# A change to a kernel

A Trainium2 kernel in Tile for eight cores. Each change is traced through the code before it is run; then its result is given, and at the end why.

## The inputs

From the reference program:

~~~python
kernel_name = 'mk_sandwich_d1_jaxref_r4_da72ca'
_drawn_inputs = setup_float32
def setup_float32(seed: int=0):
    np.random.seed(seed)
    _w = jnp.asarray
    def _L0_attn_setup():
        import jax, jax.numpy as jnp
        import numpy as np
        DIM = 256
        DIM_HEAD = 64
        HEADS = DIM // DIM_HEAD
        B, N = (2, 512)
        LN_EPS = 1e-05
        RMS_EPS = 1e-08
        def _rmsnorm(x, gamma):
            d = x.shape[-1]
            norm = jnp.linalg.norm(x, axis=-1, keepdims=True) * d ** (-0.5)
            return x / jnp.maximum(norm, RMS_EPS) * gamma
        def _layernorm(x, gamma, beta):
            mu = jnp.mean(x, axis=-1, keepdims=True)
            var = jnp.var(x, axis=-1, keepdims=True)
            return (x - mu) * jax.lax.rsqrt(var + LN_EPS) * gamma + beta
        key = jax.random.key(0)
        ks = jax.random.split(key, 8)
        s = DIM ** (-0.5)
        return {'x': jax.random.normal(ks[0], (B, N, DIM), dtype=jnp.float32), 'ln_gamma': jnp.ones((DIM,), jnp.float32), 'ln_beta': jnp.zeros((DIM,), jnp.float32), 'q_gamma': jnp.ones((DIM_HEAD,), jnp.float32), 'k_gamma': jnp.ones((DIM_HEAD,), jnp.float32), 'w_q': jax.random.normal(ks[1], (DIM, DIM), jnp.float32) * s, 'w_k': jax.random.normal(ks[2], (DIM, DIM), jnp.float32) * s, 'w_v': jax.random.normal(ks[3], (DIM, DIM), jnp.float32) * s, 'w_o': jax.random.normal(ks[4], (DIM, DIM), jnp.float32) * s, 'b_o': jnp.zeros((DIM,), jnp.float32)}
    _L0_attn_in = _L0_attn_setup()
    def _L0_ffn_setup():
        import jax, jax.numpy as jnp
        import numpy as np
        B, S, H, E = (2, 2048, 256, 8)
        SCALE = 0.5
        key = jax.random.key(0)
        k1, k2 = jax.random.split(key)
        x = jax.random.normal(k1, (B, S, H), dtype=jnp.float32)
        gate_w = jax.random.normal(k2, (E, H), dtype=jnp.float32) * 0.02
        coeff = SCALE * (1.0 + 0.05 * jnp.arange(E, dtype=jnp.float32))
        expert_w = coeff[:, None, None] * jnp.eye(H, dtype=jnp.float32)
        return {'x': x, 'gate_w': gate_w, 'expert_w': expert_w}
    _L0_ffn_in = _L0_ffn_setup()
    _d = {'L0_attn_x': _L0_attn_in['x'], 'L0_attn_ln_gamma': _L0_attn_in['ln_gamma'], 'L0_attn_ln_beta': _L0_attn_in['ln_beta'], 'L0_attn_q_gamma': _L0_attn_in['q_gamma'], 'L0_attn_k_gamma': _L0_attn_in['k_gamma'], 'L0_attn_w_q': _L0_attn_in['w_q'], 'L0_attn_w_k': _L0_attn_in['w_k'], 'L0_attn_w_v': _L0_attn_in['w_v'], 'L0_attn_w_o': _L0_attn_in['w_o'], 'L0_attn_b_o': _L0_attn_in['b_o'], 'L0_ffn_gate_w': _L0_ffn_in['gate_w'], 'L0_ffn_expert_w': _L0_ffn_in['expert_w']}
    _x0 = _d['L0_attn_x']
    _d['L0_attn_x'] = jax.random.normal(jax.random.fold_in(jax.random.key(0), 1), (2, 2048, 256), dtype=_x0.dtype)
    del _x0
    return _d
def setup_float32(seed=0):
    import zlib
    import numpy as np
    out = dict(_drawn_inputs(seed))
    spreads = {'L0_attn_ln_gamma': (1.0, 0.2),
     'L0_attn_ln_beta': (0.0, 0.1),
     'L0_attn_q_gamma': (1.0, 0.2),
     'L0_attn_k_gamma': (1.0, 0.2),
     'L0_attn_b_o': (0.0, 0.1)}
    factors = {}
    for name, (base, spread) in spreads.items():
        noise = np.random.default_rng([zlib.crc32(name.encode()), seed]).standard_normal(out[name].shape)
        drawn = base * np.exp(spread * noise) if base else spread * noise
        out[name] = jnp.asarray(drawn.astype(out[name].dtype))
    for name, factor in factors.items():
        out[name] = (out[name] * factor).astype(out[name].dtype)
    return out
def setup_inputs():
    return {k: jnp.asarray(v).astype(jnp.bfloat16) for k, v in setup_float32(0).items()}
~~~

## The kernel

This version passes the check below. Parts that the changes do not touch are left out, as marked.

~~~python
import numpy as np
from concourse import mybir
import concourse.bass as bass
from concourse.libnrt import (
    PhysicalAddress,
    get_dma_mask_from_physical,
    logical_to_physical_core_id,
)
F32 = mybir.dt.float32
BF = mybir.dt.bfloat16
U32 = mybir.dt.uint32
AF = mybir.ActivationFunctionType
ALU = mybir.AluOpType
POOL = mybir.EngineType.Pool
SP = mybir.EngineType.SP
P = 128
EPS = 1e-5
NT = 4
NH = 4
DH = 64
VW = NH * (DH + 1)
NE = 8
TAIL = ((3, "P1"), (1, "E0"), (2, "8o"), (3, "P2"), (2, "8a"), (1, "E5"), (0, "F1"), (2, "P7"), (3, "P3"), (2, "8b"),
        (3, "P4"), (0, "F2"), (1, "E7"), (3, "P5"), (0, "F3"), (2, "E1"), (3, "P6"), (1, "F1"), (2, "E7"), (3, "8o"), (1, "F2"),
        (3, "8a"), (1, "F3"), (2, "F1"), (3, "P7"), (2, "F2"), (3, "8b"), (2, "F3"), (3, "E7"), (3, "F1"), (3, "F2"), (3, "F3"))
SMAX = 60.0
def input_shard_spec():
    return {"L0_attn_x": ("core_a", ("core_b", "hbm"), None)}
def _engines(ps, pd, taken, want):
    free = get_dma_mask_from_physical(ps, pd) & ~taken
    mine = [e for e in range(16) if free >> e & 1][:want]
    assert len(mine) == want
    return sum(1 << e for e in mine)
def _constants():
    import ml_dtypes
    gsel = np.zeros((8, 4, P))
    for j in range(4):
        for hh in range(2):
            gsel[2 * j + hh, j, hh * 64:(hh + 1) * 64] = 1.0
    b = ml_dtypes.bfloat16
    return np.eye(P).astype(b), gsel.reshape(8, -1).astype(b)
def kernel(tc, ins, outs):
    nc = tc.nc
# ... lines 44 to 46 left out
    with ExitStack() as es:
        sb = es.enter_context(tc.tile_pool(name="sb", bufs=1))
        wk = es.enter_context(tc.tile_pool(name="wk", bufs=2))
        ps = es.enter_context(tc.tile_pool(name="ps", bufs=1, space=bass.MemoryType.PSUM))
        KW = 2 * 256
        VC = 2 * VW
        def kvtile(name):
            return sb.tile([P, KW + VC], BF, name=name)
        def kview(t):
            return t[:, 0:KW].rearrange("p (m k) -> p m k", m=2)
        def vview(t):
            return t[:, KW:KW + VC].rearrange("p (t h d) -> p t h d", t=2, h=NH)
        own = [kvtile(f"own{c}") for c in range(2)]
        remote = [[kvtile(f"rem{c}{i}") for i in range(3)] for c in range(2)]
        G = [sb.tile([P, 8, 256], BF, name=f"G{i}") for i in range(NT)]
        G2 = sb.tile([P, 8, NT, 256], BF, name="Gx")
        x_sb = sb.tile([P, NT, 256], BF, name="x_sb")
        wqkv = sb.tile([P, 3, 2, 256], BF, name="wqkv")
        ident_t = sb.tile([P, P], BF, name="ident")
        ident = ident_t[:]
        gsel = sb.tile([P, 4, P], BF, name="gsel")
        sel = sb.tile([P, 4, P], BF, name="sel")
        e0_t = sb.tile([P, P], BF, name="e0")
        e0 = e0_t[:]
        iota = sb.tile([P, NE, P], BF, name="iota")
        gb = sb.tile([4, P], BF, name="gb")
        gbf = sb.tile([P, 4], F32, name="gbf")
        qkg = sb.tile([8, 2, DH], BF, name="qkg")
        wo = sb.tile([P, 2, 256], BF, name="wo")
        gw = sb.tile([P, 256], BF, name="gw")
        bo = sb.tile([P, 256], BF, name="bo")
        ew = sb.tile([P, NE, 2, 256], BF, name="ew")
        eps2 = sb.tile([P, 1], F32, name="eps2")
        eps1 = sb.tile([P, 1], F32, name="eps1")
        rn = sb.tile([P, 512], BF, name="rn")
        mhalf = sb.tile([P, 4], F32, name="mhalf")
        cen = sb.tile([P, 2, 256], BF, name="cen")
        xc = sb.tile([P, NT, 256], F32, name="xc")
# ... lines 85 to 88 left out
        def wview(n):
            return ins[n].rearrange("(o p) i -> p o i", p=P)
# ... lines 91 to 134 left out
        wu = ps.tile([P, 512], F32, name="wu", tag="m", bufs=3)
        def warm(n, tag):
            w_ = ps.tile([P, 512], F32, name="wu", tag=tag, bufs=3 if tag == "m" else 1)
            for _ in range(n):
                nc.tensor.matmul(w_[:], lhsT=ident, rhs=sel[:].rearrange("p j c -> p (j c)"), start=True, stop=True)
        for _ in range(9):
            nc.tensor.matmul(wu[:], lhsT=rn[:, 0:128], rhs=rn[:], start=True, stop=True)
        def mtile(dt=F32):
            n = 512 if dt == F32 else 1024
            return ps.tile([P, n], dt, name="m", tag="m", bufs=3)
        z = sb.tile([P, NT, 256], BF, name="z")
        xnT = sb.tile([P, 2, 512], BF, name="xnT")
        qT = sb.tile([P, 2, 512], BF, name="qT")
        wqkT = sb.tile([P, 2, 512], BF, name="wqkT")
        wvT = sb.tile([P, 2, 256], BF, name="wvT")
        mv = sb.tile([P, NT, 2], F32, name="mv")
        lv = sb.tile([P, NT], F32, name="lv")
        rs = sb.tile([P, NT], F32, name="rs")
        nc.vector.memset(cen[:], -1.0 / 256)
        def stats01(c):
            for t in (2 * c, 2 * c + 1):
                st = wk.tile([P, 6], F32, name="st")
                nc.vector.bn_stats(st[:], x_sb[:, t, :])
                nc.vector.bn_aggr(mv[:, t, :], st[:])
        def rstd0(c):
            s = slice(2 * c, 2 * c + 2)
            nc.scalar.activation(lv[:, s], mv[:, s, 1], AF.Ln, scale=1.0 + EPS, bias=eps2[:])
            nc.scalar.activation(rs[:, s], lv[:, s], AF.Exp, scale=-0.5)
        def zmul(c):
            for t in (2 * c, 2 * c + 1):
                nc.vector.tensor_scalar(z[:, t, :], x_sb[:, t, :], mv[:, t, 0:1], rs[:, t:t + 1],
                                        op0=ALU.subtract, op1=ALU.mult)
        def ztrans(c):
            tp = [mtile(BF) for _ in range(2)]
            for i in range(2):
                for d in range(2):
                    nc.tensor.transpose(tp[i][:, d * 128:(d + 1) * 128],
                                        z[:, 2 * c + d, i * 128:(i + 1) * 128], ident)
            return tp
        def chunk(c):
            return slice(c * 256, (c + 1) * 256)
        def proj1(c, w):
            o = ps.tile([P, 2, 256], F32, name="proj", tag="m" if w else "O", bufs=3 if w else 1)
            for j in range(2):
                for i in range(2):
                    nc.tensor.matmul(o[:, j, :], lhsT=wqkT[:, i, (2 * w + j) * 128:(2 * w + j + 1) * 128],
                                     rhs=xnT[:, i, chunk(c)], start=(i == 0), stop=(i == 1))
            return o
        def vproj(c):
            vv = mtile()
            for d in range(2):
                for i in range(2):
                    nc.tensor.matmul(vv[:, d * 256:(d + 1) * 256],
                                     lhsT=xnT[:, i, (2 * c + d) * 128:(2 * c + d + 1) * 128], rhs=wvT[:, i, :],
                                     start=(i == 0), stop=(i == 1))
            return vv
        def vevac(c, vv, eng):
            o = vview(own[c])[:, :, :, 0:DH]
            i_ = vv[:].rearrange("p (t h d) -> p t h d", t=2, h=NH)
            if eng == "act":
                nc.scalar.copy(o, i_)
            else:
                nc.vector.tensor_copy(o, i_)
        def selmm(sq):
            ss = mtile()
            for n, j in enumerate((2, 3, 0, 1)):
                nc.tensor.matmul(ss[:, 0:256], lhsT=sel[:, j, :], rhs=sq[:, j, :], start=(n == 0), stop=(n == 3))
            return ss
        def clamp(ss):
            sc = wk.tile([8, 256], F32, name="sc")
            nc.vector.tensor_scalar(sc[:], ss[0:8, 0:256], 64.0 * 1e-16, None, op0=ALU.max)
            return sc
        def rnorm(c, sc):
            ls = wk.tile([8, 256], F32, name="ls")
            nc.scalar.activation(ls[:], sc[:], AF.Ln)
            nc.scalar.activation(rn[0:8, chunk(c)], ls[:], AF.Exp, scale=-0.5)
        def gselmm(c):
            rep = ps.tile([P, 4, 256], F32, name="rep", tag="S", bufs=2)
            for j in (2, 3, 0, 1):
                nc.tensor.matmul(rep[:, j, :], lhsT=gsel[:, j, :], rhs=rn[:, chunk(c)], start=True, stop=True)
            return rep
        sqs, qks = {}, {}
        for c_ in range(2):
            sqs[c_] = wk.tile([P, 4, 256], BF, name="sq")
            qks[c_] = wk.tile([P, 4, 256], BF, name="qks")
        def square(c, w, o):
            nc.scalar.activation(sqs[c][:, 2 * w:2 * w + 2, :], o[:], AF.Square)
        def evac(c, w, o):
            nc.vector.tensor_copy(qks[c][:, 2 * w:2 * w + 2, :], o[:])
        def mults(c, qk, rep):
            nc.vector.tensor_tensor(kview(own[c]), qk[:, 2:4, :], rep[:, 2:4, :], op=ALU.mult)
            nc.vector.tensor_tensor(qT[:, :, chunk(c)], qk[:, 0:2, :], rep[:, 0:2, :], op=ALU.mult)
        def xnevac(c, tp):
            nc.scalar.activation(xnT[:, 0, chunk(c)], tp[0][:, 0:256], AF.Identity, scale=gbf[:, 0:1], bias=gbf[:, 2:3])
            nc.vector.tensor_scalar(xnT[:, 1, chunk(c)], tp[1][:, 0:256], gbf[:, 1:2], gbf[:, 3:4],
                                    op0=ALU.mult, op1=ALU.add)
        def wtrans(ws):
            pt = ps.tile([P, 2, 2, 128], BF, name="pt", tag="S" if ws < 2 else "O", bufs=2 if ws < 2 else 1)
            for i in range(2):
                for o in range(2):
                    nc.tensor.transpose(pt[:, i, o, :], wqkv[:, ws, o, i * 128:(i + 1) * 128], ident)
            return pt
        wT4 = wqkT[:].rearrange("p i (w c) -> p i w c", w=2)
        def fold(pt):
            return pt[:].rearrange("p i o k -> p i (o k)")
# ... lines 240 to 261 left out
        gq8 = sb.tile([8, DH], F32, name="gq8")
# ... lines 263 to 286 left out
        def exchange(c):
            src, dst = own[c], remote[c]
            for arm in tc.SwitchCoreId([POOL], n=256):
                lg = arm.logical
                base4 = lg - lg % 4
                me = lg % 4
                ps_ = int(arm) % 128
                def transfer(d, taken, want, sem):
                    pd = logical_to_physical_core_id(base4 + (me ^ d), arm.node_id_4, trn_type="TRN2")
                    pa = PhysicalAddress.from_phys(pd)
                    return bass.RemoteDMATransfer(
                        dma_engine_mask=_engines(ps_, pd, taken, want), srcs=[src[:]],
                        dsts=[bass.Dst(dst[d - 1][:], rid=pa.rid, pnc=pa.pnc, write_sem=sem.sem)])
                cc.remote_dma_fused([transfer(1, 0, 16, sem_kv[c][0])], local_sem=sem_kvs[c][0])
                cc.remote_dma_fused([transfer(2, 0xff00, 8, sem_kv[c][1]), transfer(3, 0x00ff, 8, sem_kv[c][1])],
                                    local_sem=sem_kvs[c][1])
            cc.wait_inc(sem_kv[c][0], 16, acquire=[dst[0][:]])
            cc.wait_inc(sem_kv[c][1], 16, acquire=[d[:] for d in dst[1:]])
# ... lines 305 to 311 left out
        for t, chunks in runs:
            left = sum(len(c) for u, c in runs if u == t) - seen.get(t, 0) - len(chunks)
            for n, kv in enumerate(chunks):
                end = None
                if n == len(chunks) - 1:
                    end = "final" if left == 0 else "add" if t in seen else "park"
                steps.append((t, kv, n == 0, end, t in seen))
            seen[t] = seen.get(t, 0) + len(chunks)
        oloc = [sb.tile([P, NH, DH + 1], F32, name=f"oloc{t}") for t in range(NT)]
        NS = len(steps)
        Sb, PPb, Ob = {}, {}, [None]
        def qk_mm(n):
            t, pair = steps[n][0:2]
            S = ps.tile([P, 2, 2, 2, 128], F32, name="S", tag="S", bufs=2)
            kt = kview(pair)
            for j in range(2):
                for m in range(2):
                    for r in range(2):
                        rows = slice(r * 64, (r + 1) * 64)
                        nc.tensor.matmul(S[:, r, j, m, :], lhsT=kt[rows, m, j * 128:(j + 1) * 128],
                                         rhs=qT[rows, m, t * 128:(t + 1) * 128], start=True, stop=True)
            Sb[n] = S
        def expo(n):
            pp = wk.tile([P, 2, 2, 2, 128], BF, name="pp", bufs=4)
            nc.scalar.activation(pp[:], Sb.pop(n)[:], AF.Exp)
            PPb[n] = pp
        def pv_mm(n):
            t, pair, first, end, parked = steps[n]
            pp = PPb.pop(n)
            if first:
                Ob[0] = ps.tile([P, 512], F32, name="O", tag="O")
            O = Ob[0]
            vt = vview(pair)
            for j in range(2):
                for h in range(NH):
                    nc.tensor.matmul(O[:, h * 65:(h + 1) * 65], lhsT=pp[:, h % 2, j, h // 2, :],
                                     rhs=vt[:, j, h, :], start=(first and j == 0 and h == 0),
                                     stop=(end is not None and j == 1 and h == 3), skip_group_check=True)
            Ov = O[:, 0:VW].rearrange("p (h d) -> p h d", h=NH)
            if end == "park":
                nc.vector.tensor_copy(oloc[t][:], Ov)
            elif end == "add":
                nc.vector.tensor_tensor(oloc[t][:], oloc[t][:], Ov, op=ALU.add)
            elif end == "final":
                g = ffn(t, O, oloc[t] if parked else None)
                bg.append([next(g) + 1, g, t])
        woT = sb.tile([P, 2, 256], BF, name="woT")
        ewT = sb.tile([P, NE, 2, 256], BF, name="ewT")
        gwT = sb.tile([P, 2, 8], BF, name="gwT")
        def prep():
            st = wk.tile([1, 6], F32, name="bst")
            nc.vector.bn_stats(st[:], bo[0:1, :])
            bmv = wk.tile([1, 2], F32, name="bmv")
            nc.vector.bn_aggr(bmv[:], st[:])
            nc.vector.tensor_scalar(bo[0:1, :], bo[0:1, :], bmv[:, 0:1], None, op0=ALU.subtract)
            tp = mtile(BF)
            for i in range(2):
                nc.tensor.transpose(tp[:, i * 128:(i + 1) * 128], gw[:, i * 128:(i + 1) * 128], ident)
            bound()
            nc.vector.tensor_copy(gwT[:], tp[:, 0:256].rearrange("p (i k) -> p i k", i=2)[:, :, 0:8])
            yield 1
            for i in range(2):
                tp = mtile()
                for o in range(2):
                    nc.tensor.matmul(tp[:, 0:256], lhsT=wo[:, o, i * 128:(i + 1) * 128], rhs=cen[:, o, :],
                                     start=(o == 0), stop=(o == 1))
                nc.vector.tensor_copy(woT[:, i, :], tp[:, 0:256])
                yield 1
            for e in range(NE):
                tp = mtile(BF)
                for i in range(2):
                    for o in range(2):
                        c = (i * 2 + o) * 128
                        nc.tensor.transpose(tp[:, c:c + 128], ew[:, e, o, i * 128:(i + 1) * 128], ident)
                nc.vector.tensor_copy(ewT[:, e], tp[:, 0:512].rearrange("p (i k) -> p i k", i=2))
                yield 1
        g2_ = sb.tile([8, DH], F32, name="gg2")
        gm8 = sb.tile([8, 8], F32, name="gm8")
        safe_t = sb.tile([8, 1], mybir.dt.int32, name="safe")
        def bound():
            nc.vector.tensor_tensor(g2_[:], gq8[:], gq8[:], op=ALU.mult)
            nc.vector.max(gm8[:], g2_[:])
            nc.vector.tensor_scalar(safe_t[:], gm8[:, 0:1], SMAX * SMAX, None, op0=ALU.is_le)
        done = [False]
        names = ["P0", "P1", "P2", "P3", "P4", "P5", "P6", "P7", "8o", "8a", "8b"] + [f"E{e}" for e in range(NE)] + ["F1", "F2", "F3"]
        gaps = [[1, 1, 1, 2, 1, 0, 1, 1, 1, 1, 1] + [1, 1, 2, 1, 1, 1, 1] + [99] * 4,
                [2, 1, 1, 2, 1, 1, 0, 1, 1, 1, 99] + [99] * 11,
                [1, 1, 1, 2, 1, 1, 99] + [99] * 15,
                [99] * 22]
        def ffn(t, oa, ol, dst=None):
            dst = G[t][:, 0, :] if dst is None else dst
            gap = iter(gaps[t])
            def cp(o, i):
                if done[0]:
                    nc.scalar.copy(o, i)
                else:
                    nc.vector.tensor_copy(o, i)
            def rstd(src, eps, name):
                r = wk.tile([P, 1], F32, name=name + "r")
                if done[0]:
                    junk = wk.tile([P, 256], BF, name="junk")
                    ss_ = wk.tile([P, 1], F32, name=name + "q")
                    nc.scalar.activation(junk[:], src, AF.Square, accum_out=ss_[:])
                    l = wk.tile([P, 1], F32, name=name + "l")
                    nc.scalar.activation(l[:], ss_[:], AF.Ln, scale=1.0 / 256, bias=eps1[:] if eps is None else eps)
                    nc.scalar.activation(r[:], l[:], AF.Exp, scale=-0.5)
                    return r
                st = wk.tile([P, 6], F32, name=name + "s")
                nc.vector.bn_stats(st[:], src)
                mv_ = wk.tile([P, 2], F32, name=name + "m")
                nc.vector.bn_aggr(mv_[:], st[:])
                v = wk.tile([P, 1], F32, name=name + "v")
                nc.vector.tensor_scalar(v[:], mv_[:, 1:2], EPS if eps is None else eps, None, op0=ALU.add)
                nc.gpsimd.tensor_tensor(r[:], v[:], mhalf[:, 0:1], op=ALU.pow)
                return r
            t2 = oa[:, 0:VW].rearrange("p (h d) -> p h d", h=NH)
            if ol is not None:
                oav, t2 = t2, wk.tile([P, NH, DH + 1], F32, name="t2")
                nc.vector.tensor_tensor(t2[:], oav, ol[:], op=ALU.add)
            rec = wk.tile([P, NH, 1], F32, name="rec")
            nc.vector.reciprocal(rec[:], t2[:, :, DH:DH + 1])
            on = wk.tile([P, NH, DH], BF, name="on")
            nc.vector.tensor_tensor(on[:], t2[:, :, 0:DH], rec[:].to_broadcast([P, NH, DH]), op=ALU.mult)
            yield next(gap)
            def bias():
                y_ = mtile()
                nc.tensor.matmul(y_[:, 0:256], lhsT=e0, rhs=bo[:], start=True, stop=False)
                return y_
            y = bias() if done[0] else None
            tp = mtile(BF)
            onf = on[:].rearrange("p h d -> p (h d)")
            for i in range(2):
                nc.tensor.transpose(tp[:, i * 128:(i + 1) * 128], onf[:, i * 128:(i + 1) * 128], ident)
            oT = wk.tile([P, 2, 128], BF, name="oT")
            cp(oT[:], tp[:, 0:256].rearrange("p (i k) -> p i k", i=2))
            yield next(gap)
            y = y or bias()
            for i in range(2):
                nc.tensor.matmul(y[:, 0:256], lhsT=oT[:, i, :], rhs=woT[:, i, :], start=False, stop=(i == 1))
            r1 = rstd(y[:, 0:256], None, "ya")
            yield next(gap)
            x2 = wk.tile([P, 256], BF, name="x2", bufs=4)
            nc.vector.scalar_tensor_tensor(x2[:], y[:, 0:256], r1[:], xc[:, t, :], op0=ALU.mult, op1=ALU.add)
            yield next(gap)
            tp = mtile(BF)
            for i in range(2):
                nc.tensor.transpose(tp[:, i * 128:(i + 1) * 128], x2[:, i * 128:(i + 1) * 128], ident)
            x2T = wk.tile([P, 2, 128], BF, name="x2T", bufs=3)
            cp(x2T[:], tp[:, 0:256].rearrange("p (i k) -> p i k", i=2))
            yield next(gap)
            sc = mtile()
            for i in range(2):
                nc.tensor.matmul(sc[:, 0:8], lhsT=x2T[:, i, :], rhs=gwT[:, i, :], start=(i == 0), stop=(i == 1))
            m8 = wk.tile([P, 8], F32, name="m8")
            nc.vector.max(m8[:], sc[:, 0:8])
            i8 = wk.tile([P, 8], U32, name="i8")
            nc.vector.max_index(i8[:], m8[:], sc[:, 0:8])
            ix = wk.tile([P, 1], BF, name="ix")
            nc.vector.tensor_copy(ix[:], i8[:, 0:1])
            yield next(gap)
            we = wk.tile([P, 1], F32, name="we", bufs=4)
            ir = wk.tile([P, 1, 128], BF, name="ir")
            def row_scale():
                if done[0]:
                    junk = wk.tile([P, 256], BF, name="junk")
                    ss_ = wk.tile([P, 1], F32, name="zq")
                    nc.scalar.activation(junk[:], x2[:], AF.Square, accum_out=ss_[:])
                    nc.gpsimd.tensor_scalar(we[:], ss_[:], EPS / 256, EPS * EPS, op0=ALU.mult, op1=ALU.add)
                    return
                st = wk.tile([P, 6], F32, name="zs")
                nc.vector.bn_stats(st[:], x2[:])
                mv2 = wk.tile([P, 2], F32, name="zm")
                nc.vector.bn_aggr(mv2[:], st[:])
                nc.vector.tensor_scalar(we[:], mv2[:, 1:2], EPS, EPS, op0=ALU.add, op1=ALU.mult)
            def spread():
                rp = mtile()
                nc.tensor.matmul(rp[:, 0:128], lhsT=ix[:].to_broadcast([P, P]), rhs=ident, start=True, stop=True)
                cp(ir[:, 0, :], rp[:, 0:128])
            a = wk.tile([P, 256], F32, name="a", bufs=4)
            nc.gpsimd.tensor_scalar(a[:], x2[:], mv[:, t, 0:1], None, op0=ALU.add)
            for piece in (spread, row_scale) if done[0] or t == 2 else (row_scale, spread):
                piece()
                yield next(gap)
            oh = wk.tile([P, NE, 1, 128], BF, name="oh", bufs=3)
            mx = wk.tile([P, 2, NE, 128], BF, name="mx", bufs=3)
            last = t == NT - 1
            halves = (slice(0, 4), slice(4, 8))
            def hot(e):
                nc.vector.tensor_tensor(oh[:, e, 0, :], ir[:].to_broadcast([P, e.stop - e.start, 128]), iota[:, e, :],
                                        op=ALU.is_equal)
            def mask(i, e):
                nc.vector.tensor_tensor(mx[:, i, e, :], oh[:, e, 0, :],
                                        x2T[:, i:i + 1, :].to_broadcast([P, e.stop - e.start, 128]), op=ALU.mult)
            if last:
                hot(halves[0])
                yield next(gap)
                mask(0, halves[0])
                mask(1, halves[0])
                yield next(gap)
                hot(halves[1])
                mask(0, halves[1])
                mask(1, halves[1])
                yield next(gap)
                order = [(i, e) for h in halves for i in range(2) for e in range(h.start, h.stop)]
            else:
                hot(slice(0, 8))
                yield next(gap)
                for i in range(2):
                    mask(i, slice(0, 8))
                    yield next(gap)
                order = [(i, e) for i in range(2) for e in range(NE)]
            tag = (None, "O", "S", "S")[t]
            y = ps.tile([P, 512], F32, name="yt", tag=tag, bufs=2 if tag == "S" else 1) if done[0] and tag else mtile()
            for i in range(2):
                nc.tensor.matmul(y[:, i * 128:(i + 1) * 128], lhsT=x2T[:, i, :], rhs=ident, start=(i == 0), stop=False,
                                 skip_group_check=True)
            for k, (i, e) in enumerate(order):
                nc.tensor.matmul(y[:, 0:256], lhsT=mx[:, i, e, :], rhs=ewT[:, e, i, :], start=False,
                                 stop=(k == 2 * NE - 1), skip_group_check=True)
                if k % 2:
                    yield next(gap)
            st = wk.tile([P, 6], F32, name="was")
            nc.vector.bn_stats(st[:], y[:, 0:256])
            mv3 = wk.tile([P, 2], F32, name="wam")
            nc.vector.bn_aggr(mv3[:], st[:])
            r3 = wk.tile([P, 1], F32, name="war")
            l = wk.tile([P, 1], F32, name="wal")
            nc.scalar.activation(l[:], mv3[:, 1:2], AF.Ln, bias=we[:])
            nc.scalar.activation(r3[:], l[:], AF.Exp, scale=-0.5)
            u = wk.tile([P, 256], F32, name="u", bufs=3)
            yield next(gap)
            if last:
                nc.vector.tensor_scalar(u[:], y[:, 0:256], mv3[:, 0:1], None, op0=ALU.subtract)
                yield next(gap)
                nc.vector.scalar_tensor_tensor(dst, u[:], r3[:], a[:], op0=ALU.mult, op1=ALU.add)
            else:
                nm = wk.tile([P, 1], F32, name="nm")
                nc.gpsimd.tensor_scalar(nm[:], mv3[:, 0:1], r3[:], -1.0, op0=ALU.mult, op1=ALU.mult)
                nc.scalar.activation(u[:], y[:, 0:256], AF.Identity, scale=r3[:], bias=nm[:])
                yield next(gap)
                nc.gpsimd.tensor_tensor(dst, u[:], a[:], op=ALU.add)
        def send(t):
            ov = out[:, :, :].flatten_outer_dims().rearrange("(r t p) f -> t p r f", r=8, t=NT)
            final = t == NT - 1
            if final:
                for c_ in range(2):
                    for d_ in range(2):
                        cc.wait_inc(sem_kvs[c_][d_], 16, acquire_for_writing=[own[c_][:]], block_collective=True)
            for arm in tc.SwitchCoreId([POOL, SP], n=256):
                lg = arm.logical
                me = lg % 8
                if me == 0:
                    if final:
                        cc.wait_inc(sem_g[t], 16 + 2 * 8, acquire=[G[t][:, 0:4]])
                        nc.sync.dma_start(out=ov[t][:, 0:4], in_=G[t][:, 0:4])
                        cc.wait_inc(sem_gh, 4 * 8, acquire=[G[t][:, 4:8]])
                        nc.sync.dma_start(out=ov[t][:, 4:8], in_=G[t][:, 4:8])
                    else:
                        cc.wait_inc(sem_g[t], 16 + 6 * 8, acquire=[G[t][:]])
                        nc.sync.dma_start(out=ov[t], in_=G[t][:])
                else:
                    pd = logical_to_physical_core_id(lg - me, arm.node_id_4, trn_type="TRN2")
                    ps_ = int(arm) % 128
                    pa = PhysicalAddress.from_phys(pd)
                    nq = 16 if me == 1 else 8
                    cc.remote_dma_fused([bass.RemoteDMATransfer(
                        dma_engine_mask=_engines(ps_, pd, 0, nq), srcs=[G[t][:, 0, :]],
                        dsts=[bass.Dst(G[t][:, me, :], rid=pa.rid, pnc=pa.pnc, write_sem=(sem_gh if final and me >= 4 else sem_g[t]).sem)])],
                        local_sem=sem_gs[t])
                    if final:
                        for t_ in range(NT):
                            cc.wait_inc(sem_gs[t_], nq, acquire_for_writing=[G[t_][:, 0, :]], block_collective=True)
        pos = [1] * NT
        bg = []
        def pump():
            for it in bg:
                it[0] -= 1
            for it in sorted(bg[::-1], key=lambda i: i[2] is None or names[pos[i[2]]] not in ("P3", "8o", "8a", "8b")):
                while it[0] == 0:
                    it[0] = next(it[1], None)
                    if it[2] is not None:
                        pos[it[2]] += 1
                if it[0] is None:
                    bg.remove(it)
                    if it[2] is not None:
                        send(it[2])
        exchange(0)
        qk_mm(0)
        expo(0)
# ... lines 601 to 609 left out
        exchange(1)
        for t in range(NT):
            nc.gpsimd.tensor_scalar(xc[:, t, :], x_sb[:, t, :], mv[:, t, 0:1], None, op0=ALU.subtract)
        pv_mm(0)
        bg.append([1, prep(), None])
        for n in range(2, NS):
            if n == 2:
                qk_mm(2)
            expo(n)
            if n + 1 < NS:
                qk_mm(n + 1)
            pv_mm(n - 1)
            pump()
        done[0] = True
        pv_mm(NS - 1)
        safe = nc.values_load(safe_t[0:1, 0:1], min_val=0, max_val=1)
        left = {it[2]: it[1] for it in bg}
        def upto(t, name):
            while t in left and names.index(name) >= pos[t]:
                pos[t] += 1
                if next(left[t], None) is None:
                    del left[t]
                    send(t)
        for t, name in TAIL:
            upto(t, name)
        def exact(t):
            kvs = own + rem
            O = ps.tile([P, 512], F32, name="O", tag="O")
            def scores(n, rows, m):
                S = mtile()
                for d in range(2):
                    nc.tensor.matmul(S[:, d * 256:(d + 1) * 256], lhsT=qT[rows, m, t * 128:(t + 1) * 128],
                                     rhs=kview(kvs[n + d])[rows, m, :], start=True, stop=True)
                return S
            for h in range(NH):
                rows, m = slice(h % 2 * 64, h % 2 * 64 + 64), h // 2
                xm = wk.tile([P, 4], F32, name="xm")
                for n in range(0, 8, 2):
                    S = scores(n, rows, m)
                    nc.vector.tensor_reduce(xm[:, n // 2:n // 2 + 1], S[:], axis=mybir.AxisListType.X, op=ALU.max)
                nb = wk.tile([P, 1], F32, name="nb")
                nc.vector.tensor_reduce(nb[:], xm[:], axis=mybir.AxisListType.X, op=ALU.max)
                nc.vector.tensor_scalar(nb[:], nb[:], -1.0, None, op0=ALU.mult)
                for n in range(0, 8, 2):
                    S = scores(n, rows, m)
                    pr = wk.tile([P, 512], BF, name="pr")
# ... lines 656 to 659 left out
                    pT = wk.tile([P, 4, 128], BF, name="pT")
                    nc.vector.tensor_copy(pT[:], tp[:, 0:512].rearrange("p (j q) -> p j q", j=4))
                    for j in range(4):
                        nc.tensor.matmul(O[:, h * 65:(h + 1) * 65], lhsT=pT[:, j, :],
                                         rhs=vview(kvs[n + j // 2])[:, j % 2, h, :],
                                         start=(h == 0 and n == 0 and j == 0), stop=(h == NH - 1 and n == 6 and j == 3),
                                         skip_group_check=True)
            for _ in ffn(t, O, None, G2[:, 0, t, :]):
                pass
        with tc.If(safe < 1):
            for t in range(NT):
                exact(t)
            ov = out[:, :, :].flatten_outer_dims().rearrange("(r t p) f -> t p r f", r=8, t=NT)
            for arm in tc.SwitchCoreId([POOL, SP], n=256):
                lg = arm.logical
                me = lg % 8
                if me == 0:
                    cc.wait_inc(sem_g2, 16 + 6 * 8, acquire=[G2[:]])
                    for t in range(NT):
                        nc.sync.dma_start(out=ov[t], in_=G2[:, :, t, :])
                else:
                    pd = logical_to_physical_core_id(lg - me, arm.node_id_4, trn_type="TRN2")
                    ps_ = int(arm) % 128
                    pa = PhysicalAddress.from_phys(pd)
                    nq = 16 if me == 1 else 8
                    cc.remote_dma_fused([bass.RemoteDMATransfer(
                        dma_engine_mask=_engines(ps_, pd, 0, nq), srcs=[G2[:, 0]],
                        dsts=[bass.Dst(G2[:, me], rid=pa.rid, pnc=pa.pnc, write_sem=sem_g2.sem)])],
                        local_sem=sem_gs2)
                    cc.wait_inc(sem_gs2, nq, acquire_for_writing=[G2[:, 0]], block_collective=True)
~~~

## The check

Each version is built for the chip and then run in the instruction-level simulator with its race detector on. The run must end, and the outputs must be finite and agree with the reference within bounds. A version can fail by a data race, a semaphore race, a deadlock, NaN or inf, wrong values, a read of memory that it has not written, or a refusal by the build. The simulator fills memory that was never written with NaN and refuses most reads of bytes that still belong to an earlier tile. Tile gives a tile its slot at its first write; tiles of one tag take their slots in the order in which the code first writes them, while other ready work may be reordered; a deadlock over slots is found when the kernel is built.

## Change 1, to the kernel above

~~~diff
--- before.py
+++ after.py
@@ -23,6 +23,7 @@
 TAIL = ((3, "P1"), (1, "E0"), (2, "8o"), (3, "P2"), (2, "8a"), (1, "E5"), (0, "F1"), (2, "P7"), (3, "P3"), (2, "8b"),
         (3, "P4"), (0, "F2"), (1, "E7"), (3, "P5"), (0, "F3"), (2, "E1"), (3, "P6"), (1, "F1"), (2, "E7"), (3, "8o"), (1, "F2"),
         (3, "8a"), (1, "F3"), (2, "F1"), (3, "P7"), (2, "F2"), (3, "8b"), (2, "F3"), (3, "E7"), (3, "F1"), (3, "F2"), (3, "F3"))
+SLACK = .4
 SMAX = 60.0
 def input_shard_spec():
     return {"L0_attn_x": ("core_a", ("core_b", "hbm"), None)}
@@ -354,7 +355,9 @@
                 nc.vector.tensor_tensor(oloc[t][:], oloc[t][:], Ov, op=ALU.add)
             elif end == "final":
                 g = ffn(t, O, oloc[t] if parked else None)
-                bg.append([next(g) + 1, g, t])
+                next(g)
+                bg[t] = g
+                rdy[t] = run_ops([(DVEc, .34)] * parked + [(DVEc, .23), (DVEc, .34)], clk[PEc] + LAT)
         woT = sb.tile([P, 2, 256], BF, name="woT")
         ewT = sb.tile([P, NE, 2, 256], BF, name="ewT")
         gwT = sb.tile([P, 2, 8], BF, name="gwT")
@@ -369,14 +372,14 @@
                 nc.tensor.transpose(tp[:, i * 128:(i + 1) * 128], gw[:, i * 128:(i + 1) * 128], ident)
             bound()
             nc.vector.tensor_copy(gwT[:], tp[:, 0:256].rearrange("p (i k) -> p i k", i=2)[:, :, 0:8])
-            yield 1
+            yield
             for i in range(2):
                 tp = mtile()
                 for o in range(2):
                     nc.tensor.matmul(tp[:, 0:256], lhsT=wo[:, o, i * 128:(i + 1) * 128], rhs=cen[:, o, :],
                                      start=(o == 0), stop=(o == 1))
                 nc.vector.tensor_copy(woT[:, i, :], tp[:, 0:256])
-                yield 1
+                yield
             for e in range(NE):
                 tp = mtile(BF)
                 for i in range(2):
@@ -384,7 +387,7 @@
                         c = (i * 2 + o) * 128
                         nc.tensor.transpose(tp[:, c:c + 128], ew[:, e, o, i * 128:(i + 1) * 128], ident)
                 nc.vector.tensor_copy(ewT[:, e], tp[:, 0:512].rearrange("p (i k) -> p i k", i=2))
-                yield 1
+                yield
         g2_ = sb.tile([8, DH], F32, name="gg2")
         gm8 = sb.tile([8, 8], F32, name="gm8")
         safe_t = sb.tile([8, 1], mybir.dt.int32, name="safe")
@@ -394,13 +397,17 @@
             nc.vector.tensor_scalar(safe_t[:], gm8[:, 0:1], SMAX * SMAX, None, op0=ALU.is_le)
         done = [False]
         names = ["P0", "P1", "P2", "P3", "P4", "P5", "P6", "P7", "8o", "8a", "8b"] + [f"E{e}" for e in range(NE)] + ["F1", "F2", "F3"]
-        gaps = [[1, 1, 1, 2, 1, 0, 1, 1, 1, 1, 1] + [1, 1, 2, 1, 1, 1, 1] + [99] * 4,
-                [2, 1, 1, 2, 1, 1, 0, 1, 1, 1, 99] + [99] * 11,
-                [1, 1, 1, 2, 1, 1, 99] + [99] * 15,
-                [99] * 22]
+        PEc, ACTc, DVEc, PLc = range(4)
+        cost = {"P1": [(PEc, .13), (DVEc, .2)], "P2": [(PEc, .39), (DVEc, .54), (PLc, .66)], "P3": [(DVEc, .4)],
+                "P4": [(PEc, .13), (DVEc, .2), (PLc, .9)], "P5": [(PEc, .05), (DVEc, .75)],
+                "P6": [(PEc, .07), (DVEc, .2)], "P7": [(PLc, .15)],
+                "8o": [(DVEc, .6)], "8a": [(DVEc, .6)], "8b": [(DVEc, .6)], "gw": [(PEc, .13), (DVEc, 1.4)],
+                "wo": [(PEc, .26), (DVEc, .3)], "ew": [(PEc, .27), (DVEc, .34)]}
+        for e in range(NE):
+            cost[f"E{e}"] = [(PEc, .26 if e else .4)]
+        prep_names = ["gw", "wo", "wo"] + ["ew"] * NE + ["end"]
         def ffn(t, oa, ol, dst=None):
             dst = G[t][:, 0, :] if dst is None else dst
-            gap = iter(gaps[t])
             def cp(o, i):
                 if done[0]:
                     nc.scalar.copy(o, i)
@@ -421,7 +428,7 @@
                 mv_ = wk.tile([P, 2], F32, name=name + "m")
                 nc.vector.bn_aggr(mv_[:], st[:])
                 v = wk.tile([P, 1], F32, name=name + "v")
-                nc.vector.tensor_scalar(v[:], mv_[:, 1:2], EPS if eps is None else eps, None, op0=ALU.add)
+                nc.gpsimd.tensor_scalar(v[:], mv_[:, 1:2], EPS if eps is None else eps, None, op0=ALU.add)
                 nc.gpsimd.tensor_tensor(r[:], v[:], mhalf[:, 0:1], op=ALU.pow)
                 return r
             t2 = oa[:, 0:VW].rearrange("p (h d) -> p h d", h=NH)
@@ -432,7 +439,7 @@
             nc.vector.reciprocal(rec[:], t2[:, :, DH:DH + 1])
             on = wk.tile([P, NH, DH], BF, name="on")
             nc.vector.tensor_tensor(on[:], t2[:, :, 0:DH], rec[:].to_broadcast([P, NH, DH]), op=ALU.mult)
-            yield next(gap)
+            yield
             def bias():
                 y_ = mtile()
                 nc.tensor.matmul(y_[:, 0:256], lhsT=e0, rhs=bo[:], start=True, stop=False)
@@ -444,54 +451,57 @@
                 nc.tensor.transpose(tp[:, i * 128:(i + 1) * 128], onf[:, i * 128:(i + 1) * 128], ident)
             oT = wk.tile([P, 2, 128], BF, name="oT")
             cp(oT[:], tp[:, 0:256].rearrange("p (i k) -> p i k", i=2))
-            yield next(gap)
+            yield
             y = y or bias()
             for i in range(2):
                 nc.tensor.matmul(y[:, 0:256], lhsT=oT[:, i, :], rhs=woT[:, i, :], start=False, stop=(i == 1))
             r1 = rstd(y[:, 0:256], None, "ya")
-            yield next(gap)
+            yield
             x2 = wk.tile([P, 256], BF, name="x2", bufs=4)
             nc.vector.scalar_tensor_tensor(x2[:], y[:, 0:256], r1[:], xc[:, t, :], op0=ALU.mult, op1=ALU.add)
-            yield next(gap)
+            yield
             tp = mtile(BF)
             for i in range(2):
                 nc.tensor.transpose(tp[:, i * 128:(i + 1) * 128], x2[:, i * 128:(i + 1) * 128], ident)
             x2T = wk.tile([P, 2, 128], BF, name="x2T", bufs=3)
             cp(x2T[:], tp[:, 0:256].rearrange("p (i k) -> p i k", i=2))
-            yield next(gap)
+            yield
             sc = mtile()
             for i in range(2):
                 nc.tensor.matmul(sc[:, 0:8], lhsT=x2T[:, i, :], rhs=gwT[:, i, :], start=(i == 0), stop=(i == 1))
             m8 = wk.tile([P, 8], F32, name="m8")
+            i8 = wk.tile([P, 8], U32, name="i8")
+            ix = wk.tile([P, 1], BF, name="ix")
+            mv2 = None if done[0] else wk.tile([P, 2], F32, name="zm", bufs=4)
             nc.vector.max(m8[:], sc[:, 0:8])
-            i8 = wk.tile([P, 8], U32, name="i8")
+            if mv2 is not None:
+                st = wk.tile([P, 6], F32, name="zs")
+                nc.vector.bn_stats(st[:], x2[:])
             nc.vector.max_index(i8[:], m8[:], sc[:, 0:8])
-            ix = wk.tile([P, 1], BF, name="ix")
+            if mv2 is not None:
+                nc.vector.bn_aggr(mv2[:], st[:])
             nc.vector.tensor_copy(ix[:], i8[:, 0:1])
-            yield next(gap)
+            yield
             we = wk.tile([P, 1], F32, name="we", bufs=4)
             ir = wk.tile([P, 1, 128], BF, name="ir")
             def row_scale():
-                if done[0]:
-                    junk = wk.tile([P, 256], BF, name="junk")
-                    ss_ = wk.tile([P, 1], F32, name="zq")
-                    nc.scalar.activation(junk[:], x2[:], AF.Square, accum_out=ss_[:])
-                    nc.gpsimd.tensor_scalar(we[:], ss_[:], EPS / 256, EPS * EPS, op0=ALU.mult, op1=ALU.add)
+                if mv2 is not None:
+                    nc.gpsimd.tensor_scalar(we[:], mv2[:, 1:2], EPS, EPS, op0=ALU.add, op1=ALU.mult)
                     return
-                st = wk.tile([P, 6], F32, name="zs")
-                nc.vector.bn_stats(st[:], x2[:])
-                mv2 = wk.tile([P, 2], F32, name="zm")
-                nc.vector.bn_aggr(mv2[:], st[:])
-                nc.vector.tensor_scalar(we[:], mv2[:, 1:2], EPS, EPS, op0=ALU.add, op1=ALU.mult)
+                junk = wk.tile([P, 256], BF, name="junk")
+                ss_ = wk.tile([P, 1], F32, name="zq")
+                nc.scalar.activation(junk[:], x2[:], AF.Square, accum_out=ss_[:])
+                nc.gpsimd.tensor_scalar(we[:], ss_[:], EPS / 256, EPS * EPS, op0=ALU.mult, op1=ALU.add)
             def spread():
                 rp = mtile()
                 nc.tensor.matmul(rp[:, 0:128], lhsT=ix[:].to_broadcast([P, P]), rhs=ident, start=True, stop=True)
                 cp(ir[:, 0, :], rp[:, 0:128])
             a = wk.tile([P, 256], F32, name="a", bufs=4)
             nc.gpsimd.tensor_scalar(a[:], x2[:], mv[:, t, 0:1], None, op0=ALU.add)
-            for piece in (spread, row_scale) if done[0] or t == 2 else (row_scale, spread):
-                piece()
-                yield next(gap)
+            spread()
+            yield
+            row_scale()
+            yield
             oh = wk.tile([P, NE, 1, 128], BF, name="oh", bufs=3)
             mx = wk.tile([P, 2, NE, 128], BF, name="mx", bufs=3)
             last = t == NT - 1
@@ -504,21 +514,21 @@
                                         x2T[:, i:i + 1, :].to_broadcast([P, e.stop - e.start, 128]), op=ALU.mult)
             if last:
                 hot(halves[0])
-                yield next(gap)
+                yield
                 mask(0, halves[0])
                 mask(1, halves[0])
-                yield next(gap)
+                yield
                 hot(halves[1])
                 mask(0, halves[1])
                 mask(1, halves[1])
-                yield next(gap)
+                yield
                 order = [(i, e) for h in halves for i in range(2) for e in range(h.start, h.stop)]
             else:
                 hot(slice(0, 8))
-                yield next(gap)
+                yield
                 for i in range(2):
                     mask(i, slice(0, 8))
-                    yield next(gap)
+                    yield
                 order = [(i, e) for i in range(2) for e in range(NE)]
             tag = (None, "O", "S", "S")[t]
             y = ps.tile([P, 512], F32, name="yt", tag=tag, bufs=2 if tag == "S" else 1) if done[0] and tag else mtile()
@@ -529,7 +539,7 @@
                 nc.tensor.matmul(y[:, 0:256], lhsT=mx[:, i, e, :], rhs=ewT[:, e, i, :], start=False,
                                  stop=(k == 2 * NE - 1), skip_group_check=True)
                 if k % 2:
-                    yield next(gap)
+                    yield
             st = wk.tile([P, 6], F32, name="was")
             nc.vector.bn_stats(st[:], y[:, 0:256])
             mv3 = wk.tile([P, 2], F32, name="wam")
@@ -539,16 +549,16 @@
             nc.scalar.activation(l[:], mv3[:, 1:2], AF.Ln, bias=we[:])
             nc.scalar.activation(r3[:], l[:], AF.Exp, scale=-0.5)
             u = wk.tile([P, 256], F32, name="u", bufs=3)
-            yield next(gap)
+            yield
             if last:
                 nc.vector.tensor_scalar(u[:], y[:, 0:256], mv3[:, 0:1], None, op0=ALU.subtract)
-                yield next(gap)
+                yield
                 nc.vector.scalar_tensor_tensor(dst, u[:], r3[:], a[:], op0=ALU.mult, op1=ALU.add)
             else:
                 nm = wk.tile([P, 1], F32, name="nm")
                 nc.gpsimd.tensor_scalar(nm[:], mv3[:, 0:1], r3[:], -1.0, op0=ALU.mult, op1=ALU.mult)
                 nc.scalar.activation(u[:], y[:, 0:256], AF.Identity, scale=r3[:], bias=nm[:])
-                yield next(gap)
+                yield
                 nc.gpsimd.tensor_tensor(dst, u[:], a[:], op=ALU.add)
         def send(t):
             ov = out[:, :, :].flatten_outer_dims().rearrange("(r t p) f -> t p r f", r=8, t=NT)
@@ -582,19 +592,47 @@
                         for t_ in range(NT):
                             cc.wait_inc(sem_gs[t_], nq, acquire_for_writing=[G[t_][:, 0, :]], block_collective=True)
         pos = [1] * NT
-        bg = []
-        def pump():
-            for it in bg:
-                it[0] -= 1
-            for it in sorted(bg[::-1], key=lambda i: i[2] is None or names[pos[i[2]]] not in ("P3", "8o", "8a", "8b")):
-                while it[0] == 0:
-                    it[0] = next(it[1], None)
-                    if it[2] is not None:
-                        pos[it[2]] += 1
-                if it[0] is None:
-                    bg.remove(it)
-                    if it[2] is not None:
-                        send(it[2])
+        LAT = .16
+        pos = [1] * NT + [0]
+        bg, rdy, clk = {}, [0.0] * (NT + 1), [0.0] * 4
+        def run_ops(ops, at, c=None):
+            c = clk if c is None else c
+            for eng, d in ops:
+                c[eng] = max(c[eng], at) + d
+                at = c[eng] + LAT
+            return at
+        def piece(t):
+            return prep_names[pos[t]] if t == NT else names[pos[t]]
+        def held():
+            return sum(names[pos[t]] in ("P3",) or names[pos[t]][0] == "E" and names[pos[t]] != "E0" or names[pos[t]][0] == "F"
+                       for t in bg if t < NT)
+        def pump(until):
+            while True:
+                best = None
+                for t in bg:
+                    nm = piece(t)
+                    if nm not in cost or nm in ("P2", "E0") and held() >= 2:
+                        continue
+                    if t < NT and nm == "P2" and pos[NT] < 3 or nm == "P5" and pos[NT] < 1 or nm[0] == "E" and pos[NT] < 3 + NE:
+                        continue
+                    at, idle, c = rdy[t], 0.0, list(clk)
+                    for eng, d in cost[nm]:
+                        gap = max(0.0, at - max(c[eng], clk[PEc]))
+                        idle += gap * (3.0 if eng == PEc else 1.0 if eng == DVEc else 0.0)
+                        c[eng] = max(c[eng], at) + d
+                        at = c[eng] + LAT
+                    if cost[nm][0][0] == PEc and c[PEc] > until or c[DVEc] > until + 1.0 or idle > .45:
+                        continue
+                    rank = (nm[0] == "E", idle, -t)
+                    if best is None or rank < best[0]:
+                        best = (rank, t)
+                if best is None:
+                    return
+                t = best[1]; print("SCH", t, piece(t), [round(x,2) for x in clk], round(until,2))
+                rdy[t] = run_ops(cost[piece(t)], rdy[t]) if t < NT else run_ops(cost[piece(t)], 0.0) * 0
+                pos[t] += 1
+                if next(bg[t], 0) == 0:
+                    del bg[t]
         exchange(0)
         qk_mm(0)
         expo(0)
@@ -611,24 +649,30 @@
         for t in range(NT):
             nc.gpsimd.tensor_scalar(xc[:, t, :], x_sb[:, t, :], mv[:, t, 0:1], None, op0=ALU.subtract)
         pv_mm(0)
-        bg.append([1, prep(), None])
+        bg[NT] = prep()
+        clk[ACTc] = .9
+        qk_end, exp_end = 0.0, [0.0] * 2 + [.9]
         for n in range(2, NS):
             if n == 2:
                 qk_mm(2)
             expo(n)
+            clk[ACTc] = max(clk[ACTc], qk_end + .2) + .904
+            exp_end = exp_end[1:] + [clk[ACTc]]
             if n + 1 < NS:
                 qk_mm(n + 1)
+                clk[PEc] = max(clk[PEc], exp_end[1] + .13) + .31
+                qk_end = clk[PEc]
+            clk[PEc] = max(clk[PEc], exp_end[1] + .13) + .37
             pv_mm(n - 1)
-            pump()
+            print("SCH win", n); pump(exp_end[2] + SLACK)
         done[0] = True
         pv_mm(NS - 1)
         safe = nc.values_load(safe_t[0:1, 0:1], min_val=0, max_val=1)
-        left = {it[2]: it[1] for it in bg}
         def upto(t, name):
-            while t in left and names.index(name) >= pos[t]:
+            while t in bg and names.index(name) >= pos[t]:
                 pos[t] += 1
-                if next(left[t], None) is None:
-                    del left[t]
+                if next(bg[t], 0) == 0:
+                    del bg[t]
                     send(t)
         for t, name in TAIL:
             upto(t, name)
~~~

### Trace

**Step 1. Hunks in order.**
- `SLACK = .4`: a constant of a new build-time timing model.
- `pv_mm`: `bg` becomes a dict, with `next(g)`, `bg[t] = g` and `rdy[t] = run_ops(...)`.
- `prep` and `ffn`: yields lose their gap counts. `gaps` is replaced by `cost`, `prep_names` and clock indices.
- `rstd`: the `v` add moves to `nc.gpsimd` (SBUF tiles `v`, `mv_`).
- P5: `bn_stats`/`bn_aggr` of `x2` are interleaved with `max`/`max_index`. `mv2` (tag `zm`) gets 4 buffers.
- P6/P7: always `spread`, then `row_scale`. `we` is now written by gpsimd from `mv2`.
- `pump(until)`: picks pieces by modelled cost. Its `send` is gone.
- Main loop: updates `clk`, `qk_end` and `exp_end`.
- Tail: `left` is removed and `upto` works on `bg`.

**Step 2. Names and generator protocol.** Do the closures find their names? `pv_mm` uses `clk`, `LAT` and `run_ops`, which are bound before `exchange(0)`, ahead of the first printed call, `pv_mm(0)`. `[(DVEc, .34)] * parked` uses the bool `t in seen`. A bare `yield` gives None, and `None == 0` is False, so `next(bg[t], 0) == 0` is true only at exhaustion. Both are sound Python.

**Step 3. The missing `send` in `pump`.** Can a tile end inside `pump` and never be sent? `cost` has no "F1", "F2" or "F3", and `if nm not in cost` skips them. The last piece `pump` can run is "E7", so F3 is reached only in `upto`, which sends. That suspicion closes. Sends still follow TAIL's F3 order: 0, 1, 2, 3.

**Step 4. Piece names against yields.** After `next(g)` (P0), P1 to P7 are seven yields, 8o/8a/8b three, E0 to E7 eight (`if k % 2` over 16 matmuls), then F1, F2 and the end. This matches `names`. `prep` has 1 + 2 + 8 = 11 yields, matching the eleven names before "end".

**Step 5. Moved operands.** `nc.gpsimd.tensor_scalar(v[:], mv_[:, 1:2], ...)` and `we` from `mv2` touch SBUF only. The Trainium skill's PSUM page forbids PSUM to that engine, and no PSUM operand appears. `mv2` is written in P5 by `bn_aggr` and read in P7. If P5 runs with `done[0]` True, `mv2` is None and the Square branch writes `we`. A tile that crosses from loop to tail keeps its own `mv2`, so every branch has a writer.

**Step 6. Who finishes `prep`?** `woT`, `ewT`, `gwT` and `safe_t` are written only by `prep`'s pieces (`bound()` is called inside "gw"). `prep` sits at `bg[NT] = prep()`, and only `pump` advances it: `for t, name in TAIL: upto(t, name)` names tiles 0 to 3 only. So all eleven pieces must be admitted in the loop. Are they? The admission test must be run with numbers.

**Step 7. First trips.** Let e_n be ACT's modelled end for window n, with e_1 = 0.9.
- n = 2: ACT = max(0.9, 0 + 0.2) + 0.904 = 1.804. `exp_end` = [0, 0.9, 1.804]. PE = max(0, 0.9 + 0.13) + 0.31 = 1.34 and `qk_end` = 1.34. PE = max(1.34, 1.03) + 0.37 = 1.71. `until` = 1.804 + 0.4 = 2.204.
- Piece "gw" is `[(PEc, .13), (DVEc, 1.4)]`. PE goes to 1.84, `at` = 1.84 + 0.16 = 2.00, and DVE ends at 3.40. The limit in `c[DVEc] > until + 1.0` is 3.204, so "gw" is refused.
- n = 3: ACT = max(1.804, 1.54) + 0.904 = 2.708. PE = max(1.71, 1.934) + 0.31 + 0.37 = 2.614. `until` = 3.108. "gw" ends DVE at 2.614 + 0.29 + 1.4 = 4.304 against 4.108, refused again.

**Step 8. A middle trip.** In general PE ≥ e_{n-1} + 0.13 + 0.31 + 0.37 = e_{n-1} + 0.81, so "gw" ends DVE no earlier than e_{n-1} + 2.50. The limit is e_n + 1.4 = e_{n-1} + 2.304 whenever ACT is not stalled by `qk_end + .2`. Can it be stalled? The previous `qk_end` is e_{n-2} + 0.44, plus 0.2 gives e_{n-2} + 0.64, below e_{n-1} = e_{n-2} + 0.904.

Could other pieces push PE far enough to raise the limit? P2 is barred by `pos[NT] < 3`, so only P1 pieces (0.13 each) can run. Even three in one window give PE = e_{n-1} + 1.20 = e_n + 0.296, hence `qk_end` + 0.2 = e_n + 0.806, still under e_{n+1}. Extra PE time only makes "gw" later. "gw" is therefore refused in every window that includes the `qk_mm(n + 1)` term.

**Step 9. The last trip.** At n = NS - 1 the `if n + 1 < NS` body is skipped. PE ≥ e_{n-1} + 0.13 + 0.37 = e_{n-1} + 0.50. "gw" ends DVE at e_{n-1} + 0.50 + 0.29 + 1.4 = e_{n-1} + 2.19 at the earliest, within 2.304, and its idle is 0.29, under 0.45. So it can be admitted once here. The first "wo" then needs DVE at 2.19 + 0.3 = e_{n-1} + 2.49, over the limit, and is refused. The loop ends with `pos[NT]` at 1, or 0 if DVE was busier. The lines that build `runs` are left out, but this result does not depend on NS.

**Step 10. Consequence.** After the loop nothing calls `next(bg[NT])`. The two copies `nc.vector.tensor_copy(woT[:, i, :], ...)` and all eight into `ewT[:, e]` are never issued. TAIL starts with `(3, "P1")`, which needs neither. Then `(1, "E0")` advances tile 1 from P1 or P2, and its P2 piece issues `nc.tensor.matmul(y[:, 0:256], lhsT=oT[:, i, :], rhs=woT[:, i, :], ...)` on a `woT` that no instruction wrote. E0 then does the same with `ewT[:, e, i, :]`. The tiles come from plain `sb.tile` calls, and no printed line memsets them.

**Step 11. PSUM slots.** Could a slot deadlock come first? No tile passes P1 in the loop, so none holds an "m" slot when TAIL begins. Tile 3's `y` takes one at P1, tile 1's P2 `y` a second, and the transient tiles a third, so three buffers suffice. Tiles 1, 2 and 3 take their expert `y` from O, S and S, since `done[0]` is True. No cycle shows in the printed lines.

**Step 12. Weighing.** The certain fault is the abandoned `prep`: `woT` and `ewT` are read with no writer on any schedule. NaN in the output would be a later symptom of the same read. The forecast is a read of never-written memory, met at the first tail P2.

Verdict before the run: it reads memory that it has not written, or goes out of bounds (chance of passing: 4 in 100).

### Result

The version deadlocked.

~~~text
concourse.bass_interp.DeadlockException: Deadlock detected!
Tile oT_1947 (needed by I-1948, InstTensorCopy from kernel.py::415) is waiting for a slot of tag 'oT' (without tag= or offset=, a tile's tag is its name) of pool 'wk' (bufs=2); all of that tag's slots are held by oT_1697, oT_1785.
If the tiles on a line above must be live at the same time, raise bufs= for their tag or give some of them another tag.
Core 0, ins I-2036, InstBNStats from kernel.py::366 deadlocked waiting for instruction I-1948, InstTensorCopy from kernel.py::415 to start in instruction I-2036
Core 0, ins I-2038, InstBNStatsAggregate from kernel.py::368 deadlocked waiting for instruction I-2036, InstBNStats from kernel.py::366 to complete in instruction I-2038
Core 0, ins I-2039, InstTensorScalarPtr from kernel.py::369 deadlocked waiting for instruction I-2038, InstBNStatsAggregate from kernel.py::368 to complete in instruction I-2039
Core 0, ins I-2039, InstTensorScalarPtr from kernel.py::369 deadlocked waiting for instruction I-2036, InstBNStats from kernel.py::366 to complete in instruction I-2039
Core 0, ins I-2043, InstTensorTensor from kernel.py::395 deadlocked waiting for instruction I-2039, InstTensorScalarPtr from kernel.py::369 to start in instruction I-2043
Core 0, ins I-2044, InstMax from kernel.py::396 deadlocked waiting for instruction I-2043, InstTensorTensor from kernel.py::395 to complete in instruction I-2044
Core 0, ins I-2045, InstTensorScalarPtr from kernel.py::397 deadlocked waiting for instruction I-2044, InstMax from kernel.py::396 to complete in instruction I-2045
Core 0, ins I-2046, InstTensorCopy from kernel.py::374 deadlocked waiting for instruction I-2045, InstTensorScalarPtr from kernel.py::397 to start in instruction I-2046
Core 0, ins I-2056, InstReciprocal from kernel.py::439 deadlocked waiting for instruction I-2046, InstTensorCopy from kernel.py::374 to start in instruction I-2056
Core 0, ins I-2058, InstTensorTensor from kernels/tile_own_562b9
~~~

## Trying a fix

All slots of oT (bufs=2) are held by oT_1697 and oT_1785, so oT_1947's copy, I-1948, cannot start. oT lives from P1 to P2, and pump bars P2 while pos[NT] < 3. Steps 7 to 9 hold: gw misses `until + 1.0` until the last window. P1 has no such bar, so three tiles pass it. The remaining P2s are emitted in the tail; their bias reads bo, corrected by I-2039, queued behind I-1948 on DVE. Behind that stand the unwritten woT and ewT. The message is cut in its last line. A repair can admit prep early, finish it before the tail, bound oT, and start TAIL with at most one loop-held y: tile 3's P1 needs two more of m's three slots. E0's limit is the same slip.

~~~diff
--- before.py
+++ after.py
@@ -612,5 +612,7 @@
                 for t in bg:
                     nm = piece(t)
-                    if nm not in cost or nm in ("P2", "E0") and held() >= 2:
+                    if nm not in cost or nm == "P2" and held() >= 2 or nm == "E0" and held() >= 1:
+                        continue
+                    if nm == "P1" and sum(names[pos[u]] == "P2" for u in bg if u < NT) >= 2:
                         continue
                     if t < NT and nm == "P2" and pos[NT] < 3 or nm == "P5" and pos[NT] < 1 or nm[0] == "E" and pos[NT] < 3 + NE:
@@ -622,5 +624,5 @@
                         c[eng] = max(c[eng], at) + d
                         at = c[eng] + LAT
-                    if cost[nm][0][0] == PEc and c[PEc] > until or c[DVEc] > until + 1.0 or idle > .45:
+                    if cost[nm][0][0] == PEc and c[PEc] > until or c[DVEc] > until + (2.0 if t == NT else 1.0) or idle > .45:
                         continue
                     rank = (nm[0] == "E", idle, -t)
@@ -666,4 +668,8 @@
             pv_mm(n - 1)
             print("SCH win", n); pump(exp_end[2] + SLACK)
+        for t, stop in [(NT, 3 + NE)] + [(u, 4) for u in sorted(bg, key=lambda u: -pos[u]) if u < NT]:
+            while pos[t] < stop:
+                next(bg[t])
+                pos[t] += 1
         done[0] = True
         pv_mm(NS - 1)
~~~

With 2.0, gw ends DVE at 3.40 against 4.204 in the first window, and the other prep pieces follow. The drain writes whatever of woT and ewT remains and carries waiting tiles past P3, so tile 3 finds an oT slot and m holds y twice plus one transient. The risk is that TAIL meets tiles at unusual places: ix and ir have two slots each, and the modelled schedule depends on the left-out runs. That leaves moderate doubt. Chance of passing: 77 in 100.

The patched version passed the check.

The pass shows that the fault is cured in the simulator; the patched version was not run on a chip. The larger limit for `t == NT` lets `prep` go early, and the bar on P1 bounds `oT`. None of the four parts was tested alone, so the pass does not prove that each is needed. `on` has two slots too, and P0 has no such bar.

## Why change 1 failed

The rule is Tile's: a tag has `bufs` slots, and each stays held until its tile's last reader, here P2's matmul. Engine order then matters: where an engine's order is fixed, as by `tc.manual_schedule` in this kernel, work queued behind a write that waits for a slot cannot supply what that reader needs. Before the change, fixed gaps advanced `prep` at each pump and led tiles 0 to 2 from P1 on to P2, so readers kept up with writers.

On a chip. The build stops while the instructions are being ordered, so no program exists and nothing reaches a chip.

The trace in hindsight. Step 11 is where it failed. "Could a slot deadlock come first? No tile passes P1 in the loop" was followed only into the PSUM tags "m", "O" and "S". No step counted the `wk` tags that P1 fills, though each P1 takes an `oT` from a pool opened with `bufs=2`. Step 8 had already imagined "even three in one window", and `TAIL` begins with a further P1.

Steps 7 to 9 were right about starvation, and the instruction ids fit a "gw" issued late. Step 10 was right that `woT` stays unwritten, but step 12 took that read as what is met first. A slot deadlock is found at the build, and the run stopped there, so that fault was never reached. In the patched version the drain before `done[0] = True` issues whatever is left of `prep`, so the second fault is closed whatever the timing model admits.

To carry over. When a change adds a condition that holds back a tile's reader but not its writer, count how many writers can pass before the condition opens, and compare that with `bufs` of every tag between them, in SBUF pools as well as PSUM.
